# A change to a kernel

A Trainium2 kernel in Tile. Each change is traced through the code before it is run; then its result is given, and at the end why.

## The inputs

From the reference program:

~~~python
kernel_name = 'mk_recurrent_d1_jaxref_r8_95ae8a'
_drawn_inputs = setup_inputs
def setup_inputs(seed: int=0):
    np.random.seed(seed)
    _w = jnp.asarray
    def _L0_attn_setup():
        import jax, jax.numpy as jnp
        import numpy as np
        D_MODEL, N_HEADS, LATENT, ROPE = (512, 128, 64, 64)
        HEAD_DIM = D_MODEL // N_HEADS
        B, S = (2, 128)
        key = jax.random.key(seed)
        ks = jax.random.split(key, 9)
        def w(k, i, o):
            return jax.random.normal(k, (i, o), dtype=jnp.float32) * (1.0 / np.sqrt(i))
        return {'x': jax.random.normal(ks[0], (B, S, D_MODEL), dtype=jnp.float32), 'Wq_down': w(ks[1], D_MODEL, LATENT), 'Wq_up': w(ks[2], LATENT, N_HEADS * HEAD_DIM), 'Wq_rope': w(ks[3], D_MODEL, N_HEADS * ROPE), 'Wkv_down': w(ks[4], D_MODEL, LATENT), 'Wk_up': w(ks[5], LATENT, N_HEADS * HEAD_DIM), 'Wv_up': w(ks[6], LATENT, N_HEADS * HEAD_DIM), 'Wk_rope': w(ks[7], D_MODEL, ROPE), 'Wo': w(ks[8], N_HEADS * HEAD_DIM, D_MODEL)}
    _L0_attn_in = _L0_attn_setup()
    def _L0_ffn_setup():
        import jax, jax.numpy as jnp
        import numpy as np
        LORA_SCALING = 1.0 / 2.0
        def _qlora_linear(x, wq, A, B):
            w = jnp.tile(wq, (1, 4))
            base = x @ w.T
            lora = x @ A.T @ B.T
            return base + lora * LORA_SCALING
        key = jax.random.key(seed)
        ks = jax.random.split(key, 10)
        d, h, r = (512, 1376, 2)
        return {'x': jax.random.normal(ks[0], (16, 1, d), dtype=jnp.float32), 'w1q': jax.random.normal(ks[1], (h, d // 4), dtype=jnp.float32) * 0.02, 'a1': jax.random.normal(ks[2], (r, d), dtype=jnp.float32) * 0.02, 'b1': jax.random.normal(ks[3], (h, r), dtype=jnp.float32) * 0.02, 'w3q': jax.random.normal(ks[4], (h, d // 4), dtype=jnp.float32) * 0.02, 'a3': jax.random.normal(ks[5], (r, d), dtype=jnp.float32) * 0.02, 'b3': jax.random.normal(ks[6], (h, r), dtype=jnp.float32) * 0.02, 'w2q': jax.random.normal(ks[7], (d, h // 4), dtype=jnp.float32) * 0.02, 'a2': jax.random.normal(ks[8], (r, h), dtype=jnp.float32) * 0.02, 'b2': jax.random.normal(ks[9], (d, r), dtype=jnp.float32) * 0.02}
    _L0_ffn_in = _L0_ffn_setup()
    _d = {'L0_attn_x': _L0_attn_in['x'], 'L0_attn_Wq_down': _L0_attn_in['Wq_down'], 'L0_attn_Wq_up': _L0_attn_in['Wq_up'], 'L0_attn_Wq_rope': _L0_attn_in['Wq_rope'], 'L0_attn_Wkv_down': _L0_attn_in['Wkv_down'], 'L0_attn_Wk_up': _L0_attn_in['Wk_up'], 'L0_attn_Wv_up': _L0_attn_in['Wv_up'], 'L0_attn_Wk_rope': _L0_attn_in['Wk_rope'], 'L0_attn_Wo': _L0_attn_in['Wo'], 'L0_ffn_w1q': _L0_ffn_in['w1q'], 'L0_ffn_a1': _L0_ffn_in['a1'], 'L0_ffn_b1': _L0_ffn_in['b1'], 'L0_ffn_w3q': _L0_ffn_in['w3q'], 'L0_ffn_a3': _L0_ffn_in['a3'], 'L0_ffn_b3': _L0_ffn_in['b3'], 'L0_ffn_w2q': _L0_ffn_in['w2q'], 'L0_ffn_a2': _L0_ffn_in['a2'], 'L0_ffn_b2': _L0_ffn_in['b2']}
    _x0 = _d['L0_attn_x']
    _d['L0_attn_x'] = jax.random.normal(jax.random.fold_in(jax.random.key(seed), 1), (8, 256, 512), dtype=_x0.dtype)
    del _x0
    return _d
def setup_inputs(seed=0):
    import zlib
    import numpy as np
    out = dict(_drawn_inputs(seed))
    spreads = {}
    factors = {}
    for name, (base, spread) in spreads.items():
        noise = np.random.default_rng([zlib.crc32(name.encode()), seed]).standard_normal(out[name].shape)
        drawn = base * np.exp(spread * noise) if base else spread * noise
        out[name] = jnp.asarray(drawn.astype(out[name].dtype))
    for name, factor in factors.items():
        out[name] = (out[name] * factor).astype(out[name].dtype)
    return out
~~~

## The kernel

This version passes the check below.

~~~python
from contextlib import ExitStack
import concourse.bass as bass
import concourse.tile as tile
from concourse import mybir
from concourse.bass import ds
from concourse.masks import make_identity
from concourse._compat import with_exitstack
F32 = mybir.dt.float32
AF = mybir.ActivationFunctionType
ALU = mybir.AluOpType
AX = mybir.AxisListType
PSUM = bass.MemoryType.PSUM
P = 128
B, S, D = 8, 256, 512
NT = B * S
KT = D // P
H, HD, R, LAT = 128, 4, 64, 64
NG, NI = 8, 8
TB = 512
NTB = NT // TB
F = 1376
FQ = F // 4
CH = [(0, 128), (128, 128), (256, 88)]
EPS = 1e-5
QSCALE = float((HD + R) ** -0.5)
@with_exitstack
def mla_ffn_gate_kernel(
    ctx: ExitStack,
    tc: tile.TileContext,
    x: bass.AP,
    w_down: bass.AP,
    w_kr: bass.AP,
    w_up: bass.AP,
    w_v: bass.AP,
    w_rope: bass.AP,
    w_o: bass.AP,
    kmask: bass.AP,
    w1t: bass.AP,
    w3t: bass.AP,
    a13: bass.AP,
    b13: bass.AP,
    w2t: bass.AP,
    a2: bass.AP,
    b2: bass.AP,
    out: bass.AP,
):
    nc = tc.nc
    ctx.enter_context(tc.manual_schedule())
    def pool(name, bufs, stack=ctx, **kw):
        return stack.enter_context(tc.tile_pool(name=name, bufs=bufs, **kw))
    const = pool("const", 1)
    ident = const.tile([P, P], F32, name="ident")
    make_identity(nc, ident)
    wupq_sb = const.tile([P, 4, P], F32, name="wupq_sb")
    wupk_sb = const.tile([P, 4, P], F32, name="wupk_sb")
    wv_sb = const.tile([P, 4, P], F32, name="wv_sb")
    mask_sb = const.tile([P, 8], F32, name="mask_sb")
    sides_sb = const.tile([P, 2], F32, name="sides_sb")
    vpads = [const.tile([P, 8, 4, 32], F32, name=f"vpad{n}") for n in range(2)]
    dram = pool("dram", 1, space=bass.MemoryType.DRAM)
    xs_d = [dram.tile([P, 7, 2, S], F32, name=f"xs_d{n}") for n in range(NTB)]
    cs_d = [dram.tile([P, TB], F32, name=f"cs_d{n}") for n in range(NTB)]
    krs_d = [dram.tile([R, TB], F32, name=f"kr_d{n}") for n in range(NTB)]
    sums_d = [dram.tile([P, 4, 2, P], F32, name=f"sums_d{n}") for n in range(32)]
    gates_d = [dram.tile([P, D], F32, name=f"gate_d{n}") for n in range(NT // P)]
    actp = pool("act", 4)
    wp = pool("wrope", 2)
    qcp = pool("qc", 2)
    qrp = pool("qr", 4)
    vp = pool("v", 2)
    wsp = pool("wsum", 2)
    xsp = pool("xsum", 1)
    qtp = pool("qt", 1)
    ps_all = pool("ps", 8, space=PSUM)
    def bank(name):
        return ps_all.tile([P, 512], F32, tag="b", name=name)
    blocks = [(2 * p + e, sg) for p in range(B // 2) for sg in range(8) for e in range(2)]
    acts, qks, qcms, valls, vpad_of, qrs = {}, {}, {}, {}, {}, {}
    units = 4 * len(blocks) // 2
    ropes, wsums, xsums = {}, {}, {}
    def load_act(b):
        if b < B:
            acts[b] = actp.tile([P, 3, S], F32, tag="act", name=f"act_{b}")
            cols = ds(b % 2 * S, S)
            nc.sync.dma_start(out=acts[b][:, 0, :], in_=cs_d[b // 2][:, cols])
            kr = krs_d[b // 2].rearrange("(a i) s -> i a s", a=2)[:, :, cols]
            for r in range(4):
                nc.sync.dma_start(out=acts[b][32 * r : 32 * r + 32, 1:3, :], in_=kr)
    def load_rope(j):
        if j < units:
            t = wp.tile([P, KT, 4 * R], F32, tag="w", name=f"w_{j}")
            sg, u = j // 4 % 8, j % 4
            nc.sync.dma_start(out=t, in_=w_rope[sg, u // 2][:, :, ds(u % 2 * 4 * R, 4 * R)])
            ropes[j] = t
    def sum_w(j):
        if j < units:
            t = wsp.tile([P, 4, 2, P], F32, tag="ws", name=f"ws_{j}")
            if j < 32:
                q = lambda a, k: ropes[j][:, 2 * k : 2 * k + 2, a::2]
                nc.gpsimd.tensor_add(t[:, 0], q(1, 0), q(1, 1))
                nc.gpsimd.tensor_sub(t[:, 1], t[:, 0], q(0, 0))
                nc.gpsimd.tensor_sub(t[:, 2], q(0, 0), q(1, 0))
                nc.gpsimd.tensor_sub(t[:, 3], q(0, 1), t[:, 1])
                nc.sync.dma_start(out=sums_d[j], in_=t)
            else:
                nc.sync.dma_start(out=t, in_=sums_d[j % 32])
            wsums[j] = t
    def sum_x(p, xnT):
        q = lambda k, e: xnT[:, 2 * k : 2 * k + 2, ds(e * S, S)]
        for i, of in ((0, q(0, 0)), (1, q(1, 0)), (2, q(1, 1))):
            nc.sync.dma_start(out=xs_d[p][:, i], in_=of)
        t = {i: xsp.tile([P, 2, S], F32, tag=f"x{i}", name=f"xt{i}_{p}") for i in range(3, 7)}
        for i, one, two in (
            (3, q(0, 1), q(0, 0)),
            (4, q(1, 1), t[3]),
            (5, q(1, 1), q(0, 1)),
            (6, q(1, 0), t[4]),
        ):
            nc.gpsimd.tensor_sub(t[i], one, two)
            nc.sync.dma_start(out=xs_d[p][:, i], in_=t[i])
    def load_xs(p):
        if p < B // 2:
            xsums[p] = {}
            for i in (0, 4, 5, 3, 1, 6, 2):
                xsums[p][i] = xsp.tile([P, 2, S], F32, tag=f"x{i}", name=f"x{i}_{p}")
                nc.sync.dma_start(out=xsums[p][i], in_=xs_d[p][:, i])
    def product(bank_, w, x, first):
        for c in range(2):
            nc.tensor.matmul(
                bank_,
                w[:, c],
                x[:, c],
                start=first and c == 0,
                stop=c == 1,
                skip_group_check=True,
            )
    class Project:
        def __init__(self, j):
            self.j = j
            self.n, self.u = 2 * (j // 4), j % 4
            w, self.s = ropes[j], wsums[j]
            self.a = lambda a, k: w[:, 2 * k : 2 * k + 2, a::2]
            self.x = xsums[j // 32]
            if self.u == 0:
                for n in (self.n, self.n + 1):
                    qrs[n] = qrp.tile([P, 2, 8, 4, 32], F32, tag="qr", name=f"qr_{n}")
            self.banks = []
            self.e = [qtp.tile([P, S], F32, tag=f"e{i}", name=f"e{i}_{j}") for i in range(4)]
        def out(self, a, e):
            return qrs[self.n + e][:, a, :, self.u, :]
        def split(self, t):
            return t.rearrange("p (q i) -> p q i", i=32)
        def first(self):
            for i, (w, x) in enumerate(
                ((self.a(0, 0), 0), (self.s[:, 1], 4), (self.s[:, 2], 5), (self.s[:, 0], 3))
            ):
                self.banks.append(bank(f"q{i}_{self.j}")[:, 0:S])
                product(self.banks[i], w, self.x[x], True)
        def take(self, i):
            nc.scalar.copy(self.e[i], self.banks[i])
        def join(self):
            m1, m6, m7, m5 = self.e
            nc.gpsimd.tensor_add(m6, m6, m1)
            nc.gpsimd.tensor_add(m7, m7, m6)
            nc.gpsimd.tensor_add(self.out(1, 1), self.split(m7), self.split(m5))
        def second(self):
            for i, w, x in ((0, self.a(0, 1), 1), (2, self.a(1, 1), 6), (3, self.s[:, 3], 2)):
                product(self.banks[i], w, self.x[x], False)
            nc.scalar.copy(self.out(0, 0), self.split(self.banks[0]))
        def end(self):
            nc.vector.tensor_add(self.out(1, 0), self.split(self.e[1]), self.split(self.banks[2]))
            nc.vector.tensor_add(self.out(0, 1), self.split(self.e[1]), self.split(self.banks[3]))
        def all(self):
            self.first()
            for i in (0, 2, 3, 1):
                self.take(i)
            self.join()
            self.second()
            self.end()
    def prepare(b, g):
        qk = bank(f"qk_{b}_{g}")
        nc.tensor.matmul(qk[:, :S], wupq_sb[:, g, :], acts[b][:, 0, :], start=True, stop=True)
        nc.tensor.matmul(qk[:, S:], wupk_sb[:, g, :], acts[b][:, 0, :], start=True, stop=True)
        qc = qcp.tile([P, S], F32, tag="qc", name=f"qc_{b}_{g}", bufs=3)
        nc.scalar.copy(qc, qk[:, :S])
        kc = qcp.tile([P, S], F32, tag="kc", name=f"kc_{b}_{g}", bufs=3)
        nc.scalar.mul(kc, qk[:, S:], QSCALE)
        qks[b, g] = qc, kc
    def spread(n):
        b, sg = blocks[n]
        qcm = qcp.tile([P, 8, 4, 32], F32, tag="qcm", name=f"qcm_{n}")
        nc.gpsimd.tensor_mul(
            qcm,
            qks[b, sg // 2][0].rearrange("p (q i) -> p q i", i=32).unsqueeze(2).to_broadcast([P, 8, 4, 32]),
            mask_sb[:, ds(4 * (sg % 2), 4)].unsqueeze(1).unsqueeze(3).to_broadcast([P, 8, 4, 32]),
        )
        qcms[n] = qcm
    def values(b):
        vall = vp.tile([P, 8, 8, 4, HD], F32, tag="vall", name=f"vall_{b}")
        flat = vall.rearrange("p k s r d -> p (k s r d)")
        for half in range(2):
            ps = bank(f"vps_{b}_{half}")
            for k in range(4):
                for t in range(4):
                    nc.tensor.matmul(
                        ps[32 * t : 32 * t + 32, ds(k * P, P)],
                        acts[b][:, 0, ds((4 * half + k) * 32, 32)],
                        wv_sb[:, t, :],
                        start=True,
                        stop=True,
                    )
            nc.scalar.copy(flat[:, ds(half * 512, 512)], ps)
        valls[b] = vall
    def place_values(n):
        b, sg = blocks[n]
        vpad = vpads[sg % 2]
        for t in range(4):
            rows = slice(32 * t, 32 * t + 32)
            nc.gpsimd.tensor_copy(vpad[rows, :, :, 8 * t + 4 * (sg % 2) :][..., :4], valls[b][rows, :, sg])
        vpad_of[n] = vpad
    def first_phase(between):
        st = ExitStack()
        fw = pool("fw", 1, st)
        wdn_sb = fw.tile([P, KT, P], F32, name="wdn_sb")
        ck_sb = fw.tile([P, KT, P], F32, name="ck_sb")
        cks_sb = fw.tile([P, 1], F32, name="cks_sb")
        w1_sb = fw.tile([P, F], F32, name="w1_sb")
        w3_sb = fw.tile([P, F], F32, name="w3_sb")
        b13_sb = fw.tile([98, F], F32, name="b13_sb")
        w2_sb = fw.tile([P, 3, D], F32, name="w2_sb")
        a2_sb = fw.tile([P, 4, 3, 32], F32, name="a2_sb")
        f1 = pool("f1", 1, st)
        f2 = pool("f2", 2, st)
        xts, xns, xnT, xsum, mids = {}, {}, {}, {}, {}
        def load_x(tb):
            xts[tb] = []
            for n in range(4):
                t = f1.tile([P, D], F32, tag="xt", name=f"xt_{tb}_{n}", bufs=6)
                nc.sync.dma_start(out=t, in_=x[ds(tb * TB + n * P, P), :])
                xts[tb].append(t)
        load_x(0)
        with tc.tile_pool(name="ckr", bufs=1) as ckr:
            kr_raw = ckr.tile([P, KT, R], F32, name="kr_raw")
            a_raw = ckr.tile([P, KT, 34], F32, name="a_raw")
            nc.sync.dma_start(out=kr_raw, in_=w_kr.rearrange("(c p) m -> p c m", p=P)[:, :, 0:R])
            nc.sync.dma_start(out=a_raw, in_=a13.rearrange("(c p) m -> p c m", p=P))
            nc.gpsimd.memset(ck_sb, 0.0)
            nc.gpsimd.memset(cks_sb, QSCALE)
            kr_eo = kr_raw.rearrange("p c (h i a) -> p c h i a", h=2, a=2)
            for j in range(4):
                nc.gpsimd.memset(cks_sb[32 * j : 32 * j + 2], 0.5)
                nc.gpsimd.tensor_copy(
                    ck_sb[:, :, ds(32 * j, 2)], a_raw[:, :, ds(32 * (j % 2), 2)]
                )
                nc.gpsimd.tensor_copy(
                    ck_sb[:, :, ds(32 * j + 2, 16)], kr_eo[:, :, j % 2, :, j // 2]
                )
        nc.sync.dma_start(out=wdn_sb, in_=w_down.rearrange("(c p) m -> p c m", p=P))
        for n in range(2):
            for k in range(2):
                nc.sync.dma_start(
                    out=b13_sb[64 * n + 32 * k : 64 * n + 32 * k + 2, :],
                    in_=b13[32 * k : 32 * k + 2, :],
                )
        nc.sync.dma_start(out=w1_sb, in_=w1t)
        nc.sync.dma_start(out=w3_sb, in_=w3t)
        load_x(1)
        def norm(tb):
            mv = f2.tile([P, 4, 2], F32, tag="mv", name=f"mv_{tb}")
            for n in range(4):
                s6 = f2.tile([P, 6], F32, tag="st", name=f"st_{tb}_{n}")
                nc.vector.bn_stats(s6, xts[tb][n])
                nc.vector.bn_aggr(mv[:, n, :], s6)
            ve = f2.tile([P, 4], F32, tag="ve", name=f"ve_{tb}")
            nc.vector.tensor_scalar_add(ve, mv[:, :, 1], EPS)
            sq = f2.tile([P, 4], F32, tag="sq", name=f"sq_{tb}")
            nc.scalar.activation(sq, ve, AF.Sqrt)
            r0 = f2.tile([P, 4], F32, tag="r0", name=f"r0_{tb}")
            nc.vector.reciprocal(r0, sq)
            e = f2.tile([P, 4], F32, tag="e", name=f"e_{tb}")
            nc.vector.tensor_mul(e, r0, r0)
            nc.vector.tensor_mul(e, e, ve)
            nc.vector.tensor_scalar(e, e, -0.5, 1.5, ALU.mult, ALU.add)
            rstd = f2.tile([P, 4], F32, tag="rstd", name=f"rstd_{tb}")
            nc.vector.tensor_mul(rstd, r0, e)
            xns[tb] = []
            for n in range(4):
                xn = xts[tb][n]
                nc.vector.tensor_scalar(
                    xn, xn, mv[:, n, 0:1], rstd[:, n : n + 1], ALU.subtract, ALU.mult
                )
                xns[tb].append(xn)
        def turn(tb):
            a = f1.tile([P, KT, TB], F32, tag="act1", name=f"act1_{tb}")
            xnT[tb] = a
            for n in range(4):
                pt = bank(f"xpt_{tb}_{n}")
                for c in range(KT):
                    nc.tensor.transpose(pt[:, ds(c * P, P)], xns[tb][n][:, ds(c * P, P)], ident)
                pt = pt.rearrange("p (c s) -> p c s", c=KT)
                if n % 2 == 0:
                    nc.scalar.copy(a[:, 0:KT, ds(n * P, P)], pt)
                else:
                    nc.vector.tensor_copy(a[:, 0:KT, ds(n * P, P)], pt)
            xs = f2.tile([P, TB], F32, tag="xs", name=f"xs_{tb}")
            xs2 = f1.tile([P, TB], F32, tag="tmp", name=f"xs2_{tb}")
            nc.vector.tensor_add(xs, a[:, 0, :], a[:, 1, :])
            nc.gpsimd.tensor_add(xs2, a[:, 2, :], a[:, 3, :])
            nc.vector.tensor_add(xs, xs, xs2)
            xsum[tb] = xs
        def over_xn(tb, name, weights):
            ps = bank(f"{name}_{tb}")
            for c in range(KT):
                nc.tensor.matmul(
                    ps, weights[:, c, :], xnT[tb][:, c, :], start=(c == 0), stop=(c == KT - 1)
                )
            return ps
        def narrow(tb):
            mid = f2.tile([P, TB], F32, tag="mid", name=f"mid_{tb}")
            nc.vector.tensor_scalar_mul(mid, over_xn(tb, "pm", ck_sb), cks_sb[:, 0:1])
            mids[tb] = mid
            for j in range(4):
                nc.sync.dma_start(
                    out=krs_d[tb][ds(16 * j, 16), :], in_=mid[32 * j + 2 : 32 * j + 18, :]
                )
        def down(tb):
            c = f1.tile([P, TB], F32, tag="tmp", name=f"c_{tb}")
            nc.scalar.copy(c, over_xn(tb, "pp", wdn_sb))
            nc.sync.dma_start(out=cs_d[tb], in_=c)
            sum_x(tb, xnT[tb])
        sets, hTs, h4s, mid2ps = {}, {}, {}, {}
        def low(tb, u):
            n, qp = divmod(u, 2)
            off, rows = CH[n]
            sets[tb, u] = []
            for i in range(2):
                cols = ds((2 * qp + i) * FQ + off, rows)
                for k in range(2):
                    ps = bank(f"p{'xy'[k]}_{tb}_{u}_{i}")
                    r = slice(64 * i + 32 * k, 64 * i + 32 * k + 2)
                    nc.tensor.matmul(
                        ps[:rows, :], b13_sb[r, cols], mids[tb][r, :], start=True, stop=False
                    )
                    sets[tb, u].append(ps)
        def main(tb, u):
            n, qp = divmod(u, 2)
            off, rows = CH[n]
            if qp == 0:
                hTs[tb, n] = f2.tile([P, 4, TB], F32, tag="hT", name=f"hT_{tb}_{n}")
            for i in range(2):
                q = 2 * qp + i
                cols = ds(q * FQ + off, rows)
                px, py = sets[tb, u][2 * i : 2 * i + 2]
                nc.tensor.matmul(px[:rows, :], w1_sb[:, cols], xsum[tb], start=False, stop=True)
                nc.tensor.matmul(py[:rows, :], w3_sb[:, cols], xsum[tb], start=False, stop=True)
                gate = f2.tile([P, TB], F32, tag="gate", name=f"gate_{tb}_{u}_{i}")
                nc.scalar.activation(gate[:rows, :], px[:rows, :], AF.Silu)
                nc.vector.tensor_mul(hTs[tb, n][:rows, q, :], gate[:rows, :], py[:rows, :])
        def low_out(tb, n):
            off, rows = CH[n]
            h = hTs.pop((tb, n))
            if n == 0:
                mid2ps[tb] = bank(f"pm2_{tb}")
                h4s[tb] = f1.tile([P, 3, TB], F32, tag="h4", name=f"h4_{tb}")
            for q in range(4):
                nc.tensor.matmul(
                    mid2ps[tb][32 * q : 32 * q + 32, :],
                    a2_sb[:rows, q, n, :],
                    h[:rows, q, :],
                    start=(n == 0),
                    stop=(n == 2),
                )
            if n == 2:
                nc.gpsimd.memset(h4s[tb][64:96, n, :], 0.0)
            h4 = h4s[tb][:rows, n, :]
            h4b = f1.tile([P, TB], F32, tag="h4b", name=f"h4b_{tb}_{n}")
            nc.gpsimd.tensor_add(h4, h[:rows, 0, :], h[:rows, 1, :])
            nc.gpsimd.tensor_add(h4b[:rows], h[:rows, 2, :], h[:rows, 3, :])
            nc.gpsimd.tensor_add(h4, h4, h4b[:rows])
            if n == 2:
                m2 = mid2ps.pop(tb)
                to = h4s[tb][96:128, n, :]
                nc.scalar.mul(to, m2[0:32], 0.5)
                for q in range(1, 4):
                    nc.vector.scalar_tensor_tensor(
                        to, m2[32 * q : 32 * q + 32], 0.5, to, ALU.mult, ALU.add
                    )
        def gate_out(tb):
            for n in range(4):
                tt = ds(n * P, P)
                pf = bank(f"pf_{tb}_{n}")
                for k in range(3):
                    nc.tensor.matmul(
                        pf, h4s[tb][:, k, tt], w2_sb[:, k, :], start=(k == 0), stop=(k == 2)
                    )
                gs = f2.tile([P, D], F32, tag="gs", name=f"gs_{tb}_{n}")
                nc.scalar.activation(gs, pf, AF.Silu)
                nc.sync.dma_start(out=gates_d[4 * tb + n], in_=gs)
        norm(0)
        turn(0)
        narrow(0)
        between(0)
        for to, of in ((a2_sb, a2), (w2_sb, w2t), (w2_sb[96:98, 2, :], b2[0:2, :])):
            nc.sync.dma_start(out=to, in_=of)
        down(0)
        for tb in range(NTB):
            more = tb + 1 < NTB
            for u in range(6):
                low(tb, u)
                main(tb, u)
                if u in (2, 4):
                    low_out(tb, u // 2 - 1)
                if u == 1 and more:
                    norm(tb + 1)
                if u == 1 and tb + 2 < NTB:
                    load_x(tb + 2)
                if tb == NTB - 2 and u == 1:
                    between(1)
                if not more:
                    between(u + 2)
            if more:
                turn(tb + 1)
                low_out(tb, 2)
                narrow(tb + 1)
                down(tb + 1)
            else:
                low_out(tb, 2)
            gate_out(tb)
        between(8)
        st.close()
    def set_up():
        raw = qrp.tile([P, 2, 8, 4, 32], F32, tag="qr", name="raw")
        raw = raw.rearrange("p a q u i -> p (a q u i)")
        up_raw, v_raw = raw[:, 0 : 8 * P], raw[:, 8 * P : 8 * P + H * HD]
        nc.sync.dma_start(out=up_raw, in_=w_up.rearrange("l g m -> l (g m)"))
        nc.sync.dma_start(out=v_raw[64:128, :], in_=w_v)
        for t in range(4):
            nc.sync.dma_start(out=mask_sb[32 * t : 32 * t + 32, :], in_=kmask[0:32, :])
        nc.gpsimd.memset(wupq_sb[64:128], 0.0)
        nc.gpsimd.memset(wupk_sb[0:64], 0.0)
        nc.gpsimd.memset(wv_sb[0:64], 0.0)
        up = up_raw.rearrange(
            "l (g h u z j i d) -> l g h u z j i d", g=4, h=2, u=2, z=2, i=2, d=HD
        )
        vr = v_raw.rearrange("l (s u j i d) -> l s u j i d", s=8, u=2, i=2, d=HD)
        for r in range(4):
            for h in range(2):
                to = slice(32 * r + 16 * h, 32 * r + 16 * h + 16)
                of = up[:, :, h, r % 2, 0, :, r // 2, :]
                for w_sb, rows in ((wupq_sb, slice(0, 64)), (wupk_sb, slice(64, 128))):
                    nc.gpsimd.tensor_copy(
                        w_sb[rows, :, to].rearrange("l g (j d) -> l g j d", d=HD), of[rows]
                    )
            for t in range(4):
                nc.gpsimd.tensor_copy(
                    wv_sb[64:128, t, :].rearrange("l (s r d) -> l s r d", s=8, d=HD)[:, :, r],
                    vr[64:128, :, r % 2, t, r // 2, :],
                )
        nc.vector.tensor_reduce(
            sides_sb, mask_sb.rearrange("p (n e) -> p e n", e=2), AX.X, ALU.add
        )
        for n, v in enumerate(vpads):
            nc.gpsimd.memset(v, 0.0)
            for t in range(4):
                nc.gpsimd.memset(v[32 * t : 32 * t + 32, :, :, 8 * t + 4 - 4 * n :][..., :4], 1.0)
    def between(step):
        if step == 0:
            set_up()
        elif step == 1:
            load_act(0)
            load_act(1)
            for j in range(2):
                load_rope(j)
        elif step == 2:
            load_xs(0)
            for j in range(2):
                sum_w(j)
            prepare(0, 0)
            prepare(1, 0)
            spread(0)
        elif step == 3:
            values(0)
            values(1)
            place_values(0)
        elif step < 8:
            Project(step - 4).all()
            load_rope(step - 2)
            if step < 6:
                sum_w(step - 2)
        else:
            sum_w(4)
            sum_w(5)
            load_act(2)
            load_act(3)
    first_phase(between)
    w2p = pool("wo", 1)
    wo_sb = w2p.tile([P, KT, D], F32, name="wo_sb")
    wo = w_o.rearrange("(c e u t i d) m -> e u t i d c m", e=2, u=2, t=4, i=2, d=HD)
    for r in range(4):
        for t in range(4):
            for e in range(2):
                p = 32 * r + 8 * t + 4 * e
                nc.sync.dma_start(out=wo_sb[p : p + 4], in_=wo[e, r % 2, t, r // 2])
    prp = pool("pr", 6)
    tp = pool("pt", 3)
    smp = pool("sm", 2)
    op = pool("out", 2)
    scs, nmxs, prs, pts, accs, outT = {}, {}, {}, {}, {}, {}
    def score(n, f):
        b, sg = blocks[n]
        qcm, qr, kc, a = qcms[n], qrs[n], qks[b, sg // 2][1], acts[b]
        sc = [bank(f"sc_{n}_{f}_{r}").rearrange("p (h k) -> p h k", h=2) for r in range(4)]
        for part in range(3):
            for h in range(2):
                q = 2 * f + h
                for r in range(4):
                    rows = slice(32 * r, 32 * r + 32)
                    if part == 0:
                        lhs, rhs = qcm[rows, q], kc[rows, :]
                    else:
                        lhs, rhs = qr[rows, part - 1, q], a[rows, part, :]
                    nc.tensor.matmul(
                        sc[r][:, h, :],
                        lhs.rearrange("p t i -> p (t i)"),
                        rhs,
                        start=(part == 0 and h == 0),
                        stop=(part == 2),
                        skip_group_check=True,
                    )
        scs[n, f] = sc
    def maxima(n, f):
        nmx = smp.tile([P, 4, 2], F32, tag="nmx", name=f"nmx_{n}_{f}")
        for r in range(4):
            nc.vector.tensor_reduce(nmx[:, r, :], scs[n, f][r], AX.X, ALU.max, negate=True)
        nmxs[n, f] = nmx
    def exponentials(n, f, r):
        p = prp.tile([P, 2, S], F32, tag="pr", name=f"pr_{n}_{f}_{r}")
        for h in range(2):
            nc.scalar.activation(
                p[:, h, :], scs[n, f][r][:, h, :], AF.Exp, bias=nmxs[n, f][:, r, h : h + 1]
            )
        prs[n, f, r] = p
    def transpose(n, f, r):
        if f % 2 == 0:
            pts[n, f // 2, r] = tp.tile([P, 8, 4, 32], F32, tag=f"pt{r}", name=f"pt_{n}_{f}_{r}")
        nc.vector.transpose(
            pts[n, f // 2, r].rearrange("p k q i -> p q k i")[:, ds(2 * (f % 2), 2)],
            prs.pop((n, f, r)).rearrange("p h (k j) -> p h k j", j=32),
        )
    avs = {}
    def weigh(n, half):
        vpad = vpad_of[n]
        if half == 0:
            avs[n] = bank(f"av_{n}")
        av = avs[n]
        pt = [pts.pop((n, half, r)) for r in range(4)]
        for k in range(8):
            for r in range(4):
                nc.tensor.matmul(
                    av[32 * r : 32 * r + 32, ds(half * P, P)],
                    vpad[:, k, r, :],
                    pt[r][:, k].rearrange("p q i -> p (q i)"),
                    start=(k == 0),
                    stop=(k == 7),
                    skip_group_check=True,
                )
    def gather(n, cols=ds(0, S)):
        b, sg = blocks[n]
        if n not in accs:
            accs[n] = [
                smp.tile([P, S], F32, tag=f"acc{what}{sg % 2}{b % 2}", name=f"acc{what}_{n}", bufs=1)
                for what in range(2)
            ]
        for what in (1, 0):
            side = (sg + what) % 2
            nc.scalar.activation(
                accs[n][what][:, cols], avs[n][:, cols], AF.Copy, scale=sides_sb[:, side : side + 1]
            )
        if sg % 2:
            for what in (1, 0):
                one, two = accs[n - 2][what][:, cols], accs[n][what][:, cols]
                nc.gpsimd.tensor_add(one, one, two)
    def normalize(n, cols=ds(0, S)):
        b, sg = blocks[n]
        x, y = accs[n - 2]
        if sg == 1 and b not in outT:
            outT[b] = op.tile([P, 4, S], F32, tag="outT", name=f"outT_{b}", bufs=3)
        if n not in recs:
            recs[n] = smp.tile([P, S], F32, tag="rec", name=f"rec_{n}", bufs=1)
        rec = recs[n][:, cols]
        nc.vector.stream_shuffle(rec, y[:, cols], [i ^ 4 for i in range(32)])
        nc.vector.reciprocal(rec, rec)
        nc.vector.scalar_tensor_tensor(
            outT[b][:, sg // 2, cols], x[:, cols], 1.0, rec, ALU.mult, ALU.mult
        )
    recs = {}
    gxs = {}
    def load_out(b, n, spare=False):
        g, xr = (
            prp.tile([P, D], F32, tag="pr", name=f"{what}_{b}_{n}")
            if spare
            else op.tile([P, D], F32, tag=what, name=f"{what}_{b}_{n}", bufs=1)
            for what in ("g", "xr")
        )
        nc.sync.dma_start(out=g, in_=gates_d[2 * b + n])
        nc.sync.dma_start(out=xr, in_=x[ds(b * S + n * P, P), :])
        gxs[b, n] = g, xr
    pos = {}
    def put(b, n, chunks):
        if (b, n) not in pos:
            pos[b, n] = bank(f"po_{b}_{n}")
        for c in chunks:
            nc.tensor.matmul(
                pos[b, n],
                outT[b][:, c, ds(n * P, P)],
                wo_sb[:, c, :],
                start=(c == 0),
                stop=(c == KT - 1),
            )
    def give(b, n):
        g, xr = gxs.pop((b, n))
        nc.vector.tensor_mul(g, pos[b, n], g)
        nc.gpsimd.tensor_add(g, g, xr)
        nc.sync.dma_start(out=out[ds(b * S + n * P, P), :], in_=g)
    def finish(b, n):
        put(b, n, range(KT))
        give(b, n)
    last = len(blocks) - 1
    outs = {}
    for p in range(B // 2 - 1):
        for i in range(4):
            outs[16 * p + 17 + i] = 2 * p + i // 2, i % 2
    outs[last - 1] = outs.pop(16 * (B // 2 - 2) + 20)
    for n, (b, sg) in enumerate(blocks):
        for half in range(2):
            one, two = 2 * half, 2 * half + 1
            j = 2 * n + half + 4
            if half and n in outs:
                load_out(*outs[n])
            score(n, one)
            score(n, two)
            maxima(n, one)
            maxima(n, two)
            for r in range(4):
                exponentials(n, one, r)
            if j < units:
                pj = Project(j)
                pj.first()
                for r, i in enumerate((0, 2, 3, 1)):
                    exponentials(n, two, r)
                    pj.take(i)
                pj.join()
                pj.second()
            else:
                for r in range(4):
                    exponentials(n, two, r)
            for r in range(4):
                transpose(n, one, r)
            for r in range(2):
                transpose(n, two, r)
            if j < units:
                pj.end()
            for r in range(2, 4):
                transpose(n, two, r)
            if j < units and j % 32 == 31:
                load_xs(j // 32 + 1)
            if j + 2 < 32:
                sum_w(j + 1 if j + 1 >= 6 else units)
            load_rope(j + 2)
            if j + 2 >= 32:
                if j + 2 == 32:
                    sum_w(j + 1)
                sum_w(j + 2)
            if half == 0:
                if n + 2 <= last and blocks[n + 2][1] % 2 == 0:
                    prepare(blocks[n + 2][0], blocks[n + 2][1] // 2)
                if n < last:
                    spread(n + 1)
                if n >= 2 and blocks[n - 2][1] % 2:
                    normalize(n - 2)
                if n >= 1:
                    weigh(n - 1, 0)
                    weigh(n - 1, 1)
                    gather(n - 1)
                    place_values(n)
                if (sg == 7 and b % 2) or (sg == 0 and b and b % 2 == 0):
                    if b + 1 < B:
                        values(b + 1)
                if sg == 2 and b >= 2:
                    load_act(b + 2)
            elif n in outs:
                finish(*outs[n])
    early, late = ds(0, P), ds(P, P)
    weigh(last, 0)
    gather(last, early)
    for b in (B - 2, B - 1):
        for i in range(2):
            put(b, i, range(KT - 1))
    weigh(last, 1)
    gather(last, late)
    load_out(B - 2, 0)
    load_out(B - 2, 1, True)
    load_out(B - 1, 0, True)
    load_out(B - 1, 1, True)
    normalize(last - 1)
    normalize(last, early)
    put(B - 2, 0, [KT - 1])
    put(B - 2, 1, [KT - 1])
    put(B - 1, 0, [KT - 1])
    give(B - 2, 0)
    give(B - 2, 1)
    normalize(last, late)
    put(B - 1, 1, [KT - 1])
    give(B - 1, 0)
    give(B - 1, 1)
def _layouts(i):
    import numpy as np
    f = np.float32
    a = {k[3:]: np.asarray(v, f) for k, v in i.items()}
    def upper(w):
        o = np.zeros((LAT, NG, 2, 64), f)
        o[..., :32] = w.reshape(LAT, NG, 2, 32)
        return o.reshape(LAT, NG, P)
    rope = a["attn_Wq_rope"].reshape(KT, P, NG, 2, 2, 4, R)
    rope = rope.transpose(2, 4, 1, 0, 5, 3, 6).reshape(NG, 2, P, KT, 512)
    kmask = np.zeros((2, 64, NI), f)
    for n in range(NI):
        kmask[:, HD * n : HD * n + HD, n] = 1.0
    a13 = np.zeros((D, 34), f)
    a13[:, 0:2], a13[:, 32:34] = a["ffn_a1"].T, a["ffn_a3"].T
    b13 = np.zeros((34, F), f)
    b13[0:2], b13[32:34] = a["ffn_b1"].T, a["ffn_b3"].T
    w2 = np.zeros((3 * P, D), f)
    w2[:FQ] = a["ffn_w2q"].T
    a2 = np.zeros((4, 3 * P, 32), f)
    a2[:, :FQ, 0:2] = a["ffn_a2"].T.reshape(4, FQ, 2)
    b2 = np.zeros((4, 32, D), f)
    b2[:, 0:2] = a["ffn_b2"].T
    return {
        "x": a["attn_x"].reshape(NT, D),
        "w_down": np.concatenate([a["attn_Wq_down"], a["attn_Wkv_down"]], axis=1),
        "w_kr": np.concatenate([a["attn_Wk_rope"], a["attn_Wk_rope"]], axis=1),
        "w_up": np.concatenate([upper(a["attn_Wq_up"]), upper(a["attn_Wk_up"])], axis=0),
        "w_v": a["attn_Wv_up"],
        "w_rope": rope,
        "w_o": a["attn_Wo"],
        "kmask": kmask.reshape(P, NI),
        "w1t": a["ffn_w1q"].T,
        "w3t": a["ffn_w3q"].T,
        "a13": a13,
        "b13": b13,
        "w2t": w2.reshape(3, P, D).transpose(1, 0, 2),
        "a2": a2.reshape(4, 3, P, 32).transpose(2, 0, 1, 3),
        "b2": b2.reshape(P, D),
    }
def kernel(**inputs):
    import numpy as _np
    import concourse.bacc as _bacc
    import concourse.tile as _tile
    from concourse.bass_utils import run_bass_kernel_spmd as _run
    nc = _bacc.Bacc("TRN2", target_bir_lowering=False, num_devices=1)
    arrays, args = {}, []
    for name, a in _layouts(inputs).items():
        a = _np.ascontiguousarray(a)
        arrays[f"in_{name}_dram"] = a
        args.append(nc.dram_tensor(f"in_{name}_dram", a.shape, F32, kind="ExternalInput").ap())
    args.append(nc.dram_tensor("out_0_dram", (NT, D), F32, kind="ExternalOutput").ap())
    with _tile.TileContext(nc) as tc:
        mla_ffn_gate_kernel(tc, *args)
    r = _run(nc, [arrays], core_ids=[0])
    return r.results[0]["out_0_dram"].reshape(B, S, D)
~~~

## The check

Each version is built for the chip and then run in the instruction-level simulator with its race detector on. The run must end, and the outputs must be finite and agree with the reference within bounds. A version can fail by a data race, a semaphore race, a deadlock, NaN or inf, wrong values, a read of memory that it has not written, or a refusal by the build. The simulator fills memory that was never written with NaN and refuses most reads of bytes that still belong to an earlier tile. Tile gives a tile its slot at its first write; tiles of one tag take their slots in the order in which the code first writes them, while other ready work may be reordered; a deadlock over slots is found when the kernel is built. The race detector takes semaphore waits and drains, with what follows from them, as order. Queue order serves between TensorE's matmuls and transposes, except in the row-tile case below; on another engine it does not order a compute instruction's write after an earlier compute instruction's read, whatever the distance. It also counts as data races, when nothing orders them, two engines on one PSUM bank and 32-partition quadrant, reads included; two matmuls from different row tiles of one tiling mode into one bank and quadrant; and two Pool instructions in which different Q7 cores both read or both write the same 16 partitions, the cores being counted from each operand's start partition. A wait on an engine's compute instruction covers its earlier compute instructions. Most reads of SBUF or PSUM bytes last written under another tensor's name are refused, padding included.

## Change 1, to the kernel above

~~~diff
--- before.py
+++ after.py
@@ -21,6 +21,7 @@
 F = 1376
 FQ = F // 4
 CH = [(0, 128), (128, 128), (256, 88)]
+NCH = 11
 EPS = 1e-5
 QSCALE = float((HD + R) ** -0.5)
 @with_exitstack
@@ -124,16 +125,13 @@
             for i in (0, 4, 5, 3, 1, 6, 2):
                 xsums[p][i] = xsp.tile([P, 2, S], F32, tag=f"x{i}", name=f"x{i}_{p}")
                 nc.sync.dma_start(out=xsums[p][i], in_=xs_d[p][:, i])
+    def on_columns(to, w, x, start, stop):
+        for t in range(4):
+            tile_ = slice(32 * t, 32 * t + 32)
+            nc.tensor.matmul(to[tile_], w[:, tile_], x, start=start, stop=stop, skip_group_check=True)
     def product(bank_, w, x, first):
         for c in range(2):
-            nc.tensor.matmul(
-                bank_,
-                w[:, c],
-                x[:, c],
-                start=first and c == 0,
-                stop=c == 1,
-                skip_group_check=True,
-            )
+            on_columns(bank_, w[:, c], x[:, c], first and c == 0, c == 1)
     class Project:
         def __init__(self, j):
             self.j = j
@@ -179,8 +177,8 @@
             self.end()
     def prepare(b, g):
         qk = bank(f"qk_{b}_{g}")
-        nc.tensor.matmul(qk[:, :S], wupq_sb[:, g, :], acts[b][:, 0, :], start=True, stop=True)
-        nc.tensor.matmul(qk[:, S:], wupk_sb[:, g, :], acts[b][:, 0, :], start=True, stop=True)
+        on_columns(qk[:, :S], wupq_sb[:, g, :], acts[b][:, 0, :], True, True)
+        on_columns(qk[:, S:], wupk_sb[:, g, :], acts[b][:, 0, :], True, True)
         qc = qcp.tile([P, S], F32, tag="qc", name=f"qc_{b}_{g}", bufs=3)
         nc.scalar.copy(qc, qk[:, :S])
         kc = qcp.tile([P, S], F32, tag="kc", name=f"kc_{b}_{g}", bufs=3)
@@ -224,9 +222,9 @@
         wdn_sb = fw.tile([P, KT, P], F32, name="wdn_sb")
         ck_sb = fw.tile([P, KT, P], F32, name="ck_sb")
         cks_sb = fw.tile([P, 1], F32, name="cks_sb")
-        w1_sb = fw.tile([P, F], F32, name="w1_sb")
-        w3_sb = fw.tile([P, F], F32, name="w3_sb")
-        b13_sb = fw.tile([98, F], F32, name="b13_sb")
+        w1_sb = fw.tile([P, NCH, P], F32, name="w1_sb")
+        w3_sb = fw.tile([P, NCH, P], F32, name="w3_sb")
+        b13_sb = fw.tile([98, NCH, P], F32, name="b13_sb")
         w2_sb = fw.tile([P, 3, D], F32, name="w2_sb")
         a2_sb = fw.tile([P, 4, 3, 32], F32, name="a2_sb")
         f1 = pool("f1", 1, st)
@@ -238,6 +236,20 @@
                 t = f1.tile([P, D], F32, tag="xt", name=f"xt_{tb}_{n}", bufs=6)
                 nc.sync.dma_start(out=t, in_=x[ds(tb * TB + n * P, P), :])
                 xts[tb].append(t)
+        def load_chunks(to, of):
+            of = of.rearrange("p (q f) -> p q f", q=4)
+            nc.sync.dma_start(
+                out=to[:, 0:8].rearrange("p (q n) m -> p q (n m)", q=4), in_=of[:, :, 0:256]
+            )
+            nc.sync.dma_start(out=to[:, 8:11, 0:88], in_=of[:, 0:3, 256:344])
+            nc.sync.dma_start(
+                out=to[:, 8:10, 96:128],
+                in_=of[:, 3, 256:320].rearrange("p (m i) -> p m i", m=2),
+            )
+            nc.sync.dma_start(out=to[:, 10, 96:120], in_=of[:, 3, 320:344])
+        for t in (w1_sb, w3_sb, b13_sb):
+            nc.gpsimd.memset(t[:, 8:11, 88:96], 0.0)
+            nc.gpsimd.memset(t[:, 10, 120:128], 0.0)
         load_x(0)
         with tc.tile_pool(name="ckr", bufs=1) as ckr:
             kr_raw = ckr.tile([P, KT, R], F32, name="kr_raw")
@@ -258,12 +270,11 @@
         nc.sync.dma_start(out=wdn_sb, in_=w_down.rearrange("(c p) m -> p c m", p=P))
         for n in range(2):
             for k in range(2):
-                nc.sync.dma_start(
-                    out=b13_sb[64 * n + 32 * k : 64 * n + 32 * k + 2, :],
-                    in_=b13[32 * k : 32 * k + 2, :],
+                load_chunks(
+                    b13_sb[64 * n + 32 * k : 64 * n + 32 * k + 2], b13[32 * k : 32 * k + 2, :]
                 )
-        nc.sync.dma_start(out=w1_sb, in_=w1t)
-        nc.sync.dma_start(out=w3_sb, in_=w3t)
+        load_chunks(w1_sb, w1t)
+        load_chunks(w3_sb, w3t)
         load_x(1)
         def norm(tb):
             mv = f2.tile([P, 4, 2], F32, tag="mv", name=f"mv_{tb}")
@@ -311,9 +322,7 @@
         def over_xn(tb, name, weights):
             ps = bank(f"{name}_{tb}")
             for c in range(KT):
-                nc.tensor.matmul(
-                    ps, weights[:, c, :], xnT[tb][:, c, :], start=(c == 0), stop=(c == KT - 1)
-                )
+                on_columns(ps, weights[:, c, :], xnT[tb][:, c, :], c == 0, c == KT - 1)
             return ps
         def narrow(tb):
             mid = f2.tile([P, TB], F32, tag="mid", name=f"mid_{tb}")
@@ -327,41 +336,55 @@
             c = f1.tile([P, TB], F32, tag="tmp", name=f"c_{tb}")
             nc.scalar.copy(c, over_xn(tb, "pp", wdn_sb))
             nc.sync.dma_start(out=cs_d[tb], in_=c)
-            sum_x(tb, xnT[tb])
         sets, hTs, h4s, mid2ps = {}, {}, {}, {}
+        def pair(u):
+            return [2 * (i % 4) + i // 4 if i < 8 else i for i in range(2 * u, min(2 * u + 2, NCH))]
         def low(tb, u):
-            n, qp = divmod(u, 2)
-            off, rows = CH[n]
             sets[tb, u] = []
-            for i in range(2):
-                cols = ds((2 * qp + i) * FQ + off, rows)
+            for i, c in enumerate(pair(u)):
                 for k in range(2):
                     ps = bank(f"p{'xy'[k]}_{tb}_{u}_{i}")
                     r = slice(64 * i + 32 * k, 64 * i + 32 * k + 2)
                     nc.tensor.matmul(
-                        ps[:rows, :], b13_sb[r, cols], mids[tb][r, :], start=True, stop=False
+                        ps, b13_sb[r, c], mids[tb][r], start=True, stop=False, skip_group_check=True
                     )
                     sets[tb, u].append(ps)
         def main(tb, u):
-            n, qp = divmod(u, 2)
-            off, rows = CH[n]
-            if qp == 0:
+            n = u // 2
+            if u % 2 == 0:
                 hTs[tb, n] = f2.tile([P, 4, TB], F32, tag="hT", name=f"hT_{tb}_{n}")
-            for i in range(2):
-                q = 2 * qp + i
-                cols = ds(q * FQ + off, rows)
+            h = hTs[tb, n]
+            for i, c in enumerate(pair(u)):
                 px, py = sets[tb, u][2 * i : 2 * i + 2]
-                nc.tensor.matmul(px[:rows, :], w1_sb[:, cols], xsum[tb], start=False, stop=True)
-                nc.tensor.matmul(py[:rows, :], w3_sb[:, cols], xsum[tb], start=False, stop=True)
+                on_columns(px, w1_sb[:, c], xsum[tb], False, True)
+                on_columns(py, w3_sb[:, c], xsum[tb], False, True)
                 gate = f2.tile([P, TB], F32, tag="gate", name=f"gate_{tb}_{u}_{i}")
-                nc.scalar.activation(gate[:rows, :], px[:rows, :], AF.Silu)
-                nc.vector.tensor_mul(hTs[tb, n][:rows, q, :], gate[:rows, :], py[:rows, :])
+                nc.scalar.activation(gate, px, AF.Silu)
+                if c < 8:
+                    nc.vector.tensor_mul(h[:, c // 2, :], gate, py)
+                else:
+                    m = c - 8
+                    nc.vector.tensor_mul(h[0:96, m, :], gate[0:96], py[0:96])
+                    nc.vector.tensor_mul(
+                        h[32 * m : 32 * m + 32, 3, :], gate[96:128], py[96:128]
+                    )
+        def fold(tb, n):
+            rows = CH[n][1]
+            h = hTs[tb, n]
+            if n == 0:
+                h4s[tb] = f1.tile([P, 3, TB], F32, tag="h4", name=f"h4_{tb}")
+            if n == 2:
+                nc.gpsimd.memset(h4s[tb][64:96, n, :], 0.0)
+            h4 = h4s[tb][:rows, n, :]
+            h4b = f1.tile([P, TB], F32, tag="h4b", name=f"h4b_{tb}_{n}")
+            nc.gpsimd.tensor_add(h4, h[:rows, 0, :], h[:rows, 1, :])
+            nc.gpsimd.tensor_add(h4b[:rows], h[:rows, 2, :], h[:rows, 3, :])
+            nc.gpsimd.tensor_add(h4, h4, h4b[:rows])
         def low_out(tb, n):
-            off, rows = CH[n]
+            rows = CH[n][1]
             h = hTs.pop((tb, n))
             if n == 0:
                 mid2ps[tb] = bank(f"pm2_{tb}")
-                h4s[tb] = f1.tile([P, 3, TB], F32, tag="h4", name=f"h4_{tb}")
             for q in range(4):
                 nc.tensor.matmul(
                     mid2ps[tb][32 * q : 32 * q + 32, :],
@@ -371,13 +394,6 @@
                     stop=(n == 2),
                 )
             if n == 2:
-                nc.gpsimd.memset(h4s[tb][64:96, n, :], 0.0)
-            h4 = h4s[tb][:rows, n, :]
-            h4b = f1.tile([P, TB], F32, tag="h4b", name=f"h4b_{tb}_{n}")
-            nc.gpsimd.tensor_add(h4, h[:rows, 0, :], h[:rows, 1, :])
-            nc.gpsimd.tensor_add(h4b[:rows], h[:rows, 2, :], h[:rows, 3, :])
-            nc.gpsimd.tensor_add(h4, h4, h4b[:rows])
-            if n == 2:
                 m2 = mid2ps.pop(tb)
                 to = h4s[tb][96:128, n, :]
                 nc.scalar.mul(to, m2[0:32], 0.5)
@@ -386,16 +402,20 @@
                         to, m2[32 * q : 32 * q + 32], 0.5, to, ALU.mult, ALU.add
                     )
         def gate_out(tb):
+            pfs = [bank(f"pf_{tb}_{n}") for n in range(4)]
+            for ks in ((0, 1), (2,)):
+                for n in range(4):
+                    for k in ks:
+                        on_columns(
+                            pfs[n], h4s[tb][:, k, ds(n * P, P)], w2_sb[:, k, :], k == 0, k == 2
+                        )
             for n in range(4):
-                tt = ds(n * P, P)
-                pf = bank(f"pf_{tb}_{n}")
-                for k in range(3):
-                    nc.tensor.matmul(
-                        pf, h4s[tb][:, k, tt], w2_sb[:, k, :], start=(k == 0), stop=(k == 2)
-                    )
                 gs = f2.tile([P, D], F32, tag="gs", name=f"gs_{tb}_{n}")
-                nc.scalar.activation(gs, pf, AF.Silu)
+                nc.scalar.activation(gs, pfs[n], AF.Silu)
                 nc.sync.dma_start(out=gates_d[4 * tb + n], in_=gs)
+        idle = bank("idle")
+        for n in range(16):
+            nc.tensor.transpose(idle[:, ds(n % 4 * P, P)], ident, ident)
         norm(0)
         turn(0)
         narrow(0)
@@ -409,13 +429,18 @@
                 low(tb, u)
                 main(tb, u)
                 if u in (2, 4):
+                    fold(tb, u // 2 - 1)
                     low_out(tb, u // 2 - 1)
                 if u == 1 and more:
                     norm(tb + 1)
+                if u == (2 if more else 0):
+                    sum_x(tb, xnT[tb])
                 if u == 1 and tb + 2 < NTB:
                     load_x(tb + 2)
                 if tb == NTB - 2 and u == 1:
                     between(1)
+                if u == 5:
+                    fold(tb, 2)
                 if not more:
                     between(u + 2)
             if more:
@@ -426,6 +451,7 @@
             else:
                 low_out(tb, 2)
             gate_out(tb)
+        nc.scalar.activation(cks_sb, cks_sb, AF.Exp)
         between(8)
         st.close()
     def set_up():
@@ -610,17 +636,13 @@
         if (b, n) not in pos:
             pos[b, n] = bank(f"po_{b}_{n}")
         for c in chunks:
-            nc.tensor.matmul(
-                pos[b, n],
-                outT[b][:, c, ds(n * P, P)],
-                wo_sb[:, c, :],
-                start=(c == 0),
-                stop=(c == KT - 1),
+            on_columns(
+                pos[b, n], outT[b][:, c, ds(n * P, P)], wo_sb[:, c, :], c == 0, c == KT - 1
             )
-    def give(b, n):
+    def give(b, n, engine=nc.gpsimd):
         g, xr = gxs.pop((b, n))
         nc.vector.tensor_mul(g, pos[b, n], g)
-        nc.gpsimd.tensor_add(g, g, xr)
+        engine.tensor_add(g, g, xr)
         nc.sync.dma_start(out=out[ds(b * S + n * P, P), :], in_=g)
     def finish(b, n):
         put(b, n, range(KT))
@@ -654,6 +676,8 @@
             else:
                 for r in range(4):
                     exponentials(n, two, r)
+            if n == last - 1 and half:
+                finish(*outs[n])
             for r in range(4):
                 transpose(n, one, r)
             for r in range(2):
@@ -688,14 +712,13 @@
                         values(b + 1)
                 if sg == 2 and b >= 2:
                     load_act(b + 2)
-            elif n in outs:
+            elif n in outs and n != last - 1:
                 finish(*outs[n])
     early, late = ds(0, P), ds(P, P)
     weigh(last, 0)
     gather(last, early)
-    for b in (B - 2, B - 1):
-        for i in range(2):
-            put(b, i, range(KT - 1))
+    for i in range(2):
+        put(B - 2, i, range(KT - 1))
     weigh(last, 1)
     gather(last, late)
     load_out(B - 2, 0)
@@ -704,15 +727,15 @@
     load_out(B - 1, 1, True)
     normalize(last - 1)
     normalize(last, early)
-    put(B - 2, 0, [KT - 1])
-    put(B - 2, 1, [KT - 1])
+    normalize(last, late)
+    put(B - 1, 0, range(KT - 1))
+    for i in range(2):
+        put(B - 2, i, [KT - 1])
     put(B - 1, 0, [KT - 1])
-    give(B - 2, 0)
-    give(B - 2, 1)
-    normalize(last, late)
-    put(B - 1, 1, [KT - 1])
-    give(B - 1, 0)
-    give(B - 1, 1)
+    put(B - 1, 1, range(KT))
+    for b in (B - 2, B - 1):
+        for i in range(2):
+            give(b, i, nc.vector if (b, i) == (B - 1, 1) else nc.gpsimd)
 def _layouts(i):
     import numpy as np
     f = np.float32
~~~

### Trace

1. Hunks in order.
 - `NCH = 11`.
 - `on_columns` splits a matmul into four 32-column tiles; `product` and `prepare` use it.
 - `w1_sb`, `w3_sb`, `b13_sb` become `[*, 11, 128]`, with `load_chunks` and two memsets each.
 - `over_xn` uses `on_columns`; `sum_x` leaves `down`.
 - `pair`, `low`, `main` use 11 chunks: tags `b`, `hT`, `gate`.
 - `fold` takes the Pool half of `low_out`: `h4`, `h4b`.
 - `gate_out` holds four banks; `idle` bank with 16 transposes.
 - Loop: new calls to `fold` and `sum_x`; an Exp on `cks_sb`.
 - `put` and `give` change; `finish` of block `last - 1` moves; the tail is reordered.

2. `on_columns`: `to[32t:32t+32]`, `w[:, 32t:32t+32]`, K=128, M=32. Is it legal? The column tile is the output's start partition, 0/32/64/96, as the Trainium skill's TensorE page requires. All four calls use every row, so there are no different row tiles. Strided weights `a::2` followed by `[:, c]` leave `[128,128]`; slicing 32 columns keeps that form.

3. Do the start flags still accumulate correctly? The Trainium skill's PSUM page gives the zero region as bank × written quadrants. In `over_xn`, c=0 starts each quadrant once, and c=1..3 add. In `prepare`, the second half's start clears the bits of the first half, but that half is already complete, and its data stay. In `Project`, `first` sets the bits over 0:S, and `second` with `first=False` adds in banks 0, 2, 3. Correct.

4. Chunk layout. Chunks 0..7 receive `of[:, :, 0:256]` as `(q n)`, so c = 2q+n; both sides are [128,4,256]. Chunks 8..10 take q=0..2, f 256:344, into columns 0:88. q=3 sends 256:288 to chunk 8, 288:320 to chunk 9 (columns 96:128), and 320:344 to chunk 10 at 96:120. The gaps are 88:96 of chunks 8..10 and 120:128 of chunk 10, and the memsets write exactly those. Every column is therefore written in w1 and w3. In b13 only rows 0:2, 32:34, 64:66, 96:98 are read, and those four `load_chunks` calls cover them; the memset covers all 98 partitions in the gaps.

5. `pair(u)`: u=0 gives c=0,2; u=1 gives 4,6; u=2 gives 1,3; u=3 gives 5,7; u=4 gives 8,9; u=5 gives 10. With n=u//2, u=0,1 are n=0 with q=0..3, and u=2,3 are n=1. `h[:, c // 2, :]` puts each q in place.

6. Tail chunks: `h[0:96, m]` takes rows 0:88, plus silu(0)·0 = 0 in 88:96. `h[32m:32m+32, 3]` takes 96:128: m=0 is f 256:288 at rows 0:32, m=2 is f 320:344 at rows 64:88. Readers use `[:88]`, all written. Is the partition shift legal? `gate` is the only SBUF input and `py` the only PSUM input, both starting at 96, so the two-SBUF-input hang rule and the two-PSUM-input limit do not apply. The output start is a quadrant start.

7. `low` writes all 128 rows with start=True from a K=2 row tile; `main` adds with K=128 column tiles. Is this a row-tile conflict? px and py have separate banks, and each bank has one K=2 matmul; the 128-row adds are another tiling mode. The start sets bits over all four quadrants, so the adds accumulate.

8. `fold` and `low_out`. At u=2, `fold(tb,0)` allocates `h4`, then `low_out(tb,0)` pops `hT`. At u=5 `fold(tb,2)` runs, before `low_out(tb,2)`. The memset of 64:96 still precedes the adds over 0:88, and rows 96:128 come from the scalar/vector code. `hT` has two slots: (tb,2) is first written at u=4, after (tb,0) was last read at u=2. `h4` has one slot, reused only after `gate_out(tb)`. No cycle.

9. `gate_out`: four banks at once. `mid2ps` is popped earlier, and the banks of `narrow` and `down` are released by scalar or vector instructions that need nothing later on PE. k=0 starts, k=2 stops, each n in its own bank. The k=2 matmuls wait for `to`, whose writers depend only on earlier PE work. Closed.

10. `sum_x` moved. It reads `xnT[tb]` (`act1`, one slot); `turn(tb+1)` comes after the u loop, so for tb<3 the call at u=2 precedes it. At tb=3 it runs at u=0, before `between(2)` calls `load_xs(0)`. Tags x3..x6 have one slot; `xt*_3` is first written before `x*_0`, and its reads are DMAs that need only Pool. `load_xs(3)` is far later. No slot cycle.

11. `idle`: `ident` is written by `make_identity`; 16 full transposes land in one bank that nobody reads. The overwrites are in TensorE queue order with no row tiles, and the slot then frees. Exp on `cks_sb` is in place over fully written bytes ([128,1]), after the last `narrow`, with Tile ordering it after the Vector reads.

12. Space, first phase, bytes per partition:
 - Persistent: const 14912, act 12288, wrope 8192, qc 14336, qr 32768, v 8192, wsum 8192, xsum 14336, qt 4096 = 117312.
 - fw 28704 (w1, w3, b13 now 5632 each), f1 30720, f2 33216, ckr 1568.
 - Total 211520, against about 212992 (224 KiB less 16 KiB).
 The second phase, unchanged, is 117312 + 95296 = 212608, and that phase is built already. So the first phase, being smaller, fits.

13. `finish` at n=62, half=1: `outs[62]` is the popped 52, (5,1); `load_out` ran at the start of that half, and outT[5] is complete. Does the new position deadlock? `pr` has 6 slots and 8 exponentials are issued, so the last two wait for Vector transposes, which now stand behind `give`'s `tensor_mul`. That mul waits for `put`, which waits for a PSUM bank. The eight banks hold scores, but `exponentials(n, one, 0..3)` need only the first four pr slots, free after the previous half's transposes, and they release `sc` one's banks. PE proceeds, then Vector, then the transposes. j=129 ≥ 128, so no Project needs banks. No cycle. The later `elif` excludes 62, so there is no second `finish`.

14. Tail. `put(B-2, i, range(3))` reads chunks from earlier blocks. `normalize(last-1)` writes outT[6] chunk 3; the two `normalize(last, ...)` calls write outT[7] chunk 3. Then `put(6,i,[3])`, `put(7,0,[3])` and `put(7,1,range(4))` follow their writers. Four po banks plus `av` fit in eight. `rec` has one slot: rec_62 is last read before rec_63 is written. The spare loads use six pr slots, as six tiles. `give(7,1)` adds on Vector with g and xr both at partition 0; Tile puts in the wait on the preceding mul.

15. Weighing: no fault found. The riskiest new access is `finish` ahead of the transposes at n=62, closed by the four `exponentials(n, one, r)` that free banks without those transposes; next is the packed q=3 tail, closed by `load_chunks` with its two memsets. The forecast is that it passes; remaining doubt lies in builder checks on the new operand forms.

Verdict before the run: it passes the check (chance of passing: 88 in 100).

### Result

The version passed the check. It also gave the right result on a Trainium2 chip.

## Why change 1 passed

A near version deadlocked:

~~~text
DeadlockException: Deadlock detected!
Tile xt3_3_1840 (needed by I-1844, InstTensorTensor from kernel.py::120) is waiting for a slot of tag 'x3' of pool 'xsum' (bufs=1); all of that tag's slots are held by x3_0_1640.
Tile q0_1_1970 (needed by I-1971, InstMatmult from kernel.py::131) is waiting for a slot of tag 'b' of pool 'ps' (bufs=8); all of that tag's slots are held by pm2_3_1832, px_3_3_0_1936, px_3_3_1_1940, py_3_3_0_1938, py_3_3_1_1942, q0_0_1858, q2_0_1876, q3_0_1885.
If the tiles on a line above must be live at the same time, raise bufs= for their tag or give some of them another tag.
  line 789, in kernel: with _tile.TileContext(nc) as tc:
~~~

From that version to this one:

~~~diff
--- before.py
+++ after.py
@@ -346,5 +346,7 @@
                     ps = bank(f"p{'xy'[k]}_{tb}_{u}_{i}")
                     r = slice(64 * i + 32 * k, 64 * i + 32 * k + 2)
-                    nc.tensor.matmul(ps, b13_sb[r, c], mids[tb][r, :], start=True, stop=False)
+                    nc.tensor.matmul(
+                        ps, b13_sb[r, c], mids[tb][r], start=True, stop=False, skip_group_check=True
+                    )
                     sets[tb, u].append(ps)
         def main(tb, u):
@@ -432,5 +434,5 @@
                 if u == 1 and more:
                     norm(tb + 1)
-                if u == 2:
+                if u == (2 if more else 0):
                     sum_x(tb, xnT[tb])
                 if u == 1 and tb + 2 < NTB:
~~~

The easiest place to break is tag `x3` of pool `xsum` (`xsp = pool("xsum", 1)`, one slot). It is shared by the temporaries `xt{i}_{p}` of `sum_x` and the long-lived `x{i}_{p}` of `load_xs`. `x3_0` is read by every `Project` with `j // 32 == 0`, most of which stand after the first phase, so its slot is not freed for a long time.

In block tb = 3, `between(u + 2)` reaches `load_xs(0)` at u = 0. The line `if u == (2 if more else 0):` puts `sum_x(3, ...)` before that call, so `xt3_3` is written first and released after its subtractions and its store.

The near version had `if u == 2:`, after `x3_0` held the slot. Its message says so: `xt3_3_1840` waits for a slot of `x3`, held by `x3_0_1640`. `Project(0)` follows, and its `join` runs on Pool behind the blocked `tensor_sub`; its `end` needs that join, so `q2_0` and `q3_0` likely stay held. `q0_1_1970` then finds all eight banks taken, so the Projects that must finish with `x3_0` cannot run. The rule (one slot, first writes in code order) comes from the stated check; the cycle comes from the message.

The shown `skip_group_check=True` hunk is not named by the deadlock.

The trace in hindsight. The forecast was right. Step 10 decided it: it placed the u = 0 call before `load_xs(0)` and saw that tags x3 to x6 have one slot, with `xt*_3` first.

One phrase there is false: "its reads are DMAs that need only Pool". The tile `t[3]` is also read by the `tensor_sub` for i = 4, and `t[4]` by that for i = 6. The conclusion stands, since those are Pool instructions of the same function.

The space sums recount to 211520 and 212608. The result settles the open doubt of step 15 over builder checks on the new operand forms. Step 15 called the `finish` move riskiest; the near version broke at the order of step 10.

To carry over. When a change moves a call that writes temporaries of a one-slot tag, check, in the last trip too, that it still precedes the first write of a long-lived tile of that tag, whose readers may need work that stands behind the moved call on its engine.
